# A change to a kernel

A Trainium2 kernel in raw Bass. Each change is traced through the code before it is run; then its result is given, and at the end why.

## The inputs

The reference program's inputs, by name, type and shape:

~~~text
L0_attn_x: float32 [16, 512, 256]
L0_attn_Wq: float32 [256, 256]
L0_attn_bq: float32 [256]
L0_attn_Wk: float32 [256, 256]
L0_attn_bk: float32 [256]
L0_attn_Wv: float32 [256, 256]
L0_attn_bv: float32 [256]
L0_attn_Wo: float32 [256, 256]
L0_ffn_router_w: float32 [8, 256]
L0_ffn_router_b: float32 [8]
L0_ffn_temperature: float32 [1]
L0_ffn_wg: float32 [8, 256, 512]
L0_ffn_wp: float32 [8, 256, 512]
L0_ffn_wo: float32 [8, 512, 256]
~~~

## The kernel

This version passes the check below. Parts that the changes do not touch are left out, as marked.

~~~python
from contextlib import ExitStack
import concourse.bass as bass
from concourse import mybir
ALU = mybir.AluOpType
ACT = mybir.ActivationFunctionType
AX_X = mybir.AxisListType.X
F32 = mybir.dt.float32
U32 = mybir.dt.uint32
BF16 = mybir.dt.bfloat16
P = 128
NEG = -1.0e9
LN_EPS = 1e-5
Q_PART = (0, 0, 1, 0, 2, 1)
K_PART = (0, 1, 0, 2, 0, 1)
PAIRS = len(Q_PART)
MISC = [
    ("q_proj", 1, 0, "act", "cur", (0, 1, 3, 4)),
    ("xn_cols", 0, 1, "act", "routed", (5,)),
    ("xn_cols", 1, 0, "act", "routed", (7,)),
    ("max_rows", 3, 1, "act", "prev", (7,)),
    ("k_proj", 1, 0, "act", "cur", (9, 11, 12, 13)),
    ("router", 0, 1, "dve", "routed", (10,)),
    ("out_rows", 1, 1, "dve", "prev", (13,)),
    ("v_proj", 0, 0, "dve", "cur", (16, 17, 19, 20)),
    ("col_sums", 0, 1, "act", "routed", (21,)),
    ("max_rows", 0, 1, "act", "cur", (24,)),
    ("out_rows", 2, 1, "dve", "prev", (27,)),
    ("v_proj", 1, 0, "dve", "cur", (29, 31, 33, 34)),
    ("col_sums", 1, 1, "act", "routed", (32,)),
    ("x_cols", 0, 1, "act", "next", (35,)),
    ("x_cols", 1, 0, "act", "next", (38,)),
    ("max_rows", 1, 1, "act", "cur", (38,)),
    ("out_rows", 3, 1, "dve", "prev", (40,)),
    ("q_proj", 0, 0, "act", "next", (41, 43, 44, 45)),
    ("col_sums", 2, 1, "act", "routed", (43,)),
    ("att_cols", 0, 1, "act", "prev", (46,)),
    ("k_proj", 0, 0, "act", "next", (47, 48, 49, 51)),
    ("att_cols", 1, 1, "act", "prev", (49,)),
    ("att_out", 0, 1, "dve", "prev", (52, 53, 55, 56)),
    ("ranks", 0, 0, "dve", "routed", (54,)),
    ("att_out", 1, 0, "dve", "prev", (57, 59, 60, 61)),
    ("max_rows", 2, 1, "act", "cur", (58,)),
    ("out_rows", 0, 1, "dve", "cur", (60,)),
]
def same_batch(arg):
    return arg < 3
def present(b, who):
    return {"cur": b < 16, "prev": 0 < b < 17, "next": b < 15, "routed": b > 1}[who]
def bank_of(name, arg):
    return next(bank for n, a, bank, _, _, _ in MISC if (n, a) == (name, arg))
def jobs_before(b, name, arg):
    n = 0
    for other, a, bank, _, who, _ in MISC:
        if (other, a) == (name, arg):
            return n
        if bank == bank_of(name, arg) and present(b, who):
            n += 1
    raise ValueError(name)
def jobs_in(b, bank):
    return sum(1 for _, _, bk, _, who, _ in MISC if bk == bank and present(b, who))
def filled(b, name, arg):
    bank = bank_of(name, arg)
    if isinstance(b, int):
        return sum(jobs_in(i, bank) for i in range(b)) + jobs_before(b, name, arg) + 1
    ahead = jobs_in(0, bank) + jobs_in(1, bank) - 2 * jobs_in(2, bank)
    return b * jobs_in(2, bank) + (ahead + jobs_before(2, name, arg) + 1)
def build(nc, x, Wq, bq, Wk, bk, Wv, bv, Wo, router_w, router_b, temperature, wg, wp, wo, out, dbg=None):
    B, N, E = x.shape
    H, D = 16, E // 16
    NE, _, FF = wg.shape
    KT = E // P
    TT = N // P
    GROUPS, GH = 4, 4
    STEP = GH * TT
    UNITS = GROUPS * STEP
    QROWS = PAIRS * D
    MASK_ROW = QROWS
    MAX_ROW = QROWS + 2
    SROWS = MAX_ROW + 3
    K_LAST, K_FIRST, MINUS, Q_FIRST, Q_LAST = range(5)
    BATCH_TILES = B * TT
    SCALE = float(D) ** -0.5
    J = BATCH_TILES
    TOP = 2
    REGION = B * N + P
    MIN_TILES = TOP * B * N // P
    NT = (TOP * B * N + NE * (P - 1)) // P
    ROW = E + 2
    ITERS = 3
    IOTAS = 9
    ROUTE_START = 12
    PERIOD = 11
    FT = FF // P
    assert out.shape[0] == B * N + P
    assert (B, TT, KT, H) == (16, 4, 2, 16)
    with ExitStack() as ctx:
        def sb(name, shape, dt):
            return ctx.enter_context(nc.sbuf_tensor(name, shape, dt))
        def psum(name, shape, dt):
            return ctx.enter_context(nc.psum_tensor(name, shape, dt))
        def sem(name):
            return ctx.enter_context(nc.semaphore(name))
# ... lines 103 to 111 left out
        xin = sb("xin", [P, TT, E], F32)
# ... lines 113 to 126 left out
        mxparts = sb("mxparts", [P, 2, TT, 3, GH], BF16)
# ... lines 128 to 148 left out
        sc = sb("sc", [P, TT, NE], F32)
        ex = sb("ex", [P, TT, NE], F32)
        row_red = sb("row_red", [P, TT], F32)
        row_log = sb("row_log", [P, TT], F32)
        col_red = sb("col_red", [P, 2, NE], F32)
        col_log = sb("col_log", [P, NE], F32)
        gates = sb("gates", [P, TT, NE], F32)
        match = sb("match", [P, TT, NE], F32)
        sel = sb("sel", [P, TOP, TT, NE], F32)
        chosen = sb("chosen", [P, TT + 1, NE], F32)
        topv = sb("topv", [P, TOP, TT], F32)
        slotf = sb("slotf", [P, TT, NE], F32)
        posf = sb("posf", [P, TOP, TT], F32)
# ... lines 162 to 190 left out
        slots_d = nc.dram_tensor("slots_scratch", (NE * REGION + (NT - MIN_TILES + 1) * P, ROW), F32, kind="Internal").ap()
# ... lines 192 to 208 left out
        s1_full, s1_read = sem("s1_full"), sem("s1_read")
# ... lines 210 to 214 left out
        job_read = [sem("job_read0"), sem("job_read1")]
        split_step = sem("split_step")
        parts_set = [sem("parts_set0"), sem("parts_set1")]
        msplit_step = sem("msplit_step")
        mhigh_set = sem("mhigh_set")
# ... lines 220 to 222 left out
        base_set = sem("base_set")
        base_stored = sem("base_stored")
        tinv_set = sem("tinv_set")
        less_row_max, row_exp_set = sem("less_row_max"), sem("row_exp_set")
        row_sum_set, row_log_set = sem("row_sum_set"), sem("row_log_set")
        part_max_set, col_max_set = sem("part_max_set"), sem("col_max_set")
        less_col_max, col_exp_set = sem("less_col_max"), sem("col_exp_set")
        balanced, gates_set = sem("balanced"), sem("gates_set")
        route_const = sem("route_const")
        iota_set = sem("iota_set")
        route_chain = sem("route_chain")
        dve_chain = sem("dve_chain")
        sel_set = sem("sel_set")
# ... lines 236 to 255 left out
        def is_reg(v):
            return not isinstance(v, int)
        def wait(eng, s, v):
            if is_reg(v) or v > 0:
                eng.wait_ge(s, v)
        def wait_apart(eng, s, v):
            wait(eng, s, v)
            if is_reg(v):
                eng.sem_inc(passed, 1)
        def here(b, who):
            return True if is_reg(b) else present(b, who)
        def over_batches(eng, body):
            for b in range(3):
                body(b)
            with eng.Fori(3, B - 1) as b:
                body(b)
            for b in range(B - 1, B + 2):
                body(b)
        def emptied(b, at, engine):
            return [(n, a) for n, a, _, e, who, places in MISC
                    if places[-1] + 1 == at and e == engine and here(b, who)]
        def wait_other(eng, sems, b, name, arg, bank):
            if bank_of(name, arg) != bank:
                wait(eng, sems[bank_of(name, arg)], filled(b, name, arg))
        def wait_job(eng, b, name, arg):
            wait(eng, job_full[bank_of(name, arg)], filled(b, name, arg))
        @block.tensor
        def _(pe):
            def mm(o, l, r, start=True, stop=True):
                return nc.tensor.matmul(o, l, r, start=start, stop=stop)
# ... lines 286 to 371 left out
            def score_max(b, g, s):
                n = b * UNITS + g * STEP + s
                h, t = GH * g + s // TT, s % TT
                if s == 0:
                    pe.wait_ge(stack_placed[g], (b + 1) * 16 * 2 * PAIRS)
                    if not is_reg(b) and b == 0:
                        pe.wait_ge(edges_placed, 16 * 7)
                wait(pe, s1_read, n - 1)
                mm(s1[:, s % 2, :], qst[0:MAX_ROW, h, t * P:(t + 1) * P], kst[0:MAX_ROW, h, :]).then_inc(s1_full, 1)
            def score_keys(b, g, u):
                n = b * UNITS + g * STEP + u
                h, t = GH * g + u % GH, u // GH
                if u == 0:
                    pe.wait_ge(max_placed[g], (b + 1) * 16 * 3)
                wait(pe, exp_done, n - {0: 1, 1: 4, 2: 4}.get(u, 3) + 1)
                mm(s2[:, u % 3, :], kst[0:SROWS, h, t * P:(t + 1) * P], qst[0:SROWS, h, :]).then_inc(s2_full, 1)
            def weigh_values(b, g, t):
                pe.wait_ge(exp_done, b * UNITS + g * STEP + GH * (t + 1))
                if t == 0:
                    wait(pe, o_read, b * GROUPS + g)
                    name = ("v_proj", g // 2)
                    vb = b
                    wait(pe, job_read[bank_of(*name)], filled(vb, *name))
                for j in range(GH):
                    last = mm(pv[32 * j:32 * j + 32, :], vau[:, t, GH * g + j, :], prob[:, t % 2, j, :],
                              t == 0, t == TT - 1)
                last.then_inc(pv_part, 1)
            def body(b):
                for step in range(GROUPS):
                    g2 = (step + 2) % GROUPS
                    b2 = b if step >= 2 else b - 1
                    g3 = (step + 1) % GROUPS
                    b3 = b if step >= 3 else b - 1
                    do2 = here(b, "cur" if step >= 2 else "prev")
                    do3 = here(b, "cur" if step >= 3 else "prev")
                    for s in range(STEP):
                        if here(b, "cur"):
                            score_max(b, step, s)
                        if do2:
                            score_keys(b2, g2, s)
                        if s == 2 and do3:
                            weigh_values(b3, g3, TT - 1)
                        if s in (6, 10, 14) and do2:
                            weigh_values(b2, g2, (s - 6) // 4)
                        for name, arg, _, _, who, places in MISC:
                            if STEP * step + s in places and here(b, who):
                                job(b, name, arg, places.index(STEP * step + s), len(places))
# ... lines 419 to 433 left out
            def turn_in(i):
                pe.wait_ge(tin_loaded, 16 * (i + 1))
                wait(pe, tinT_read, i)
                for e in range(KT):
                    last = nc.tensor.transpose(tile_t[:, e * P:(e + 1) * P], tin[:, e * P:(e + 1) * P], ident[:, :])
                last.then_inc(tinT_full, 1)
            def up(i, w, o, expert, full, read):
                pe.wait_ge(tinT_read, i + 1)
                wait(pe, read, i)
                for e in range(KT):
                    last = nc.tensor.matmul(o, tinT[:, e, :], w[:, bass.ds(expert * KT + e, 1), :],
                                            start=e == 0, stop=e == KT - 1)
                last.then_inc(full, 1)
            def turn_hidden(i):
                pe.wait_ge(h_set, i + 1)
                wait(pe, hT_read, i)
                for f in range(FT):
                    last = nc.tensor.transpose(tile_hT[:, f * P:(f + 1) * P], hsb[:, f * P:(f + 1) * P], ident[:, :])
                last.then_inc(hT_full, 1)
            def down(i, expert):
                pe.wait_ge(hT_read, i + 1)
                wait(pe, y_read, i)
                for f in range(FT):
                    last = nc.tensor.matmul(tile_y, hT[:, f, :], wos[:, bass.ds(expert * FT + f, 1), :],
                                            start=f == 0, stop=f == FT - 1)
                last.then_inc(y_full, 1)
# ... lines 460 to 485 left out
        def _(act):
            def copy(o, i):
                return nc.scalar.activation(o, i, ACT.Copy)
# ... lines 489 to 507 left out
            for e in range(KT):
                act.wait_ge(w_turned, 10 + e)
                copy(xc[:, e, :], s1[:, e, :]).then_inc(w_copied, 1)
            def project_out(qk, m, src, dst):
                scale = SCALE if qk == 0 else 1.0
                return nc.scalar.activation(dst, src, ACT.Identity, bias=bias[:, m, qk:qk + 1], scale=scale)
            for qk in range(2):
                act.wait_ge(w_turned, 12 + qk)
                project_out(qk, 0, misc[:, qk, :], qk32[:, qk, 0, :])
                project_out(qk, 0, misc[:, qk, :], parts[:, 0, qk, 0, :]).then_inc(w_copied, 1)
            def job(b, name, arg):
                bank = bank_of(name, arg)
# ... lines 520 to 538 left out
                elif name == "att_cols":
                    if is_reg(b) or b > 1:
                        wait_other(act, job_full, b - 1, "att_out", 1, bank)
                    last = copy(attc[:, arg, :], src)
                elif name == "xn_cols":
                    if is_reg(b) or b > 2:
                        wait_other(act, job_full, b - 1, "router", 0, bank)
                    last = copy(xnc[:, arg, :], src)
                elif name == "col_sums":
                    last = nc.scalar.activation(col_log[:, :], src[:, 0:NE], ACT.Ln)
                last.then_inc(job_read[bank], 1)
            def exps(b, g, u):
                n = b * UNITS + g * STEP + u
                t = u // GH
                act.wait_ge(s2_full, n + 1)
                if u % GH == 0:
                    wait(act, pv_part, (b * GROUPS + g) * TT + t - 1)
                nc.scalar.activation(prob[:, t % 2, u % GH, :], s2[:, u % 3, :], ACT.Exp).then_inc(exp_done, 1)
            def outputs(b, g):
                n = b * GROUPS + g
                act.wait_ge(pv_part, (n + 1) * TT)
                pg = (g - 1) % GROUPS
                pb = b if g else b - 1
                it = pb + 1 if pg else pb
                if is_reg(n) or n > 0:
                    wait(act, job_full[bank_of("out_rows", pg)], filled(it, "out_rows", pg))
                copy(o32[:, :], pv[:, :]).then_inc(o_read, 1)
            def route(n, at):
                at -= ROUTE_START
                it = at // PERIOD
                if 0 <= it < ITERS:
                    if at % PERIOD == 1:
                        act.wait_ge(less_row_max, n * ITERS + it + 1)
                        nc.scalar.activation(ex[:, :, :], sc[:, :, :], ACT.Exp).then_inc(row_exp_set, 1)
                    if at % PERIOD == 3:
                        act.wait_ge(row_sum_set, n * ITERS + it + 1)
                        nc.scalar.activation(row_log[:, :], row_red[:, :], ACT.Ln).then_inc(row_log_set, 1)
                    if at % PERIOD == 7:
                        act.wait_ge(less_col_max, n * ITERS + it + 1)
                        nc.scalar.activation(ex[:, :, :], sc[:, :, :], ACT.Exp).then_inc(col_exp_set, 1)
                elif at == PERIOD * ITERS + 1:
                    act.wait_ge(balanced, n + 1)
                    nc.scalar.activation(gates[:, :, :], sc[:, :, :], ACT.Exp).then_inc(gates_set, 1)
            def body(b):
                for step in range(GROUPS):
                    g2 = (step + 2) % GROUPS
                    b2 = b if step >= 2 else b - 1
                    g3 = (step + 1) % GROUPS
                    b3 = b if step >= 3 else b - 1
                    for s in range(STEP):
                        if here(b, "cur" if step >= 2 else "prev"):
                            exps(b2, g2, s)
                        if s == 3 and here(b, "cur" if step >= 3 else "prev"):
                            outputs(b3, g3)
                        if here(b, "routed"):
                            route(b - 2, STEP * step + s)
                        for name, arg in emptied(b, STEP * step + s, "act"):
                            job(b, name, arg)
            over_batches(act, body)
            def tile(i, first=False, last=False):
                if not last:
                    act.wait_ge(g_full, i + 1)
                    wait(act, h_set, i)
                    nc.scalar.activation(gsb[:, :], s1[:, 0, :], ACT.Relu).then_inc(g_read, 1)
                if not first:
                    act.wait_ge(hT_full, i)
                    wait(act, y_full, i - 1)
                    copy(hT[:, :, :], s2[:, 0, :].rearrange("p (f n) -> p f n", f=FT)).then_inc(hT_read, 1)
            tile(0, first=True)
            tile(1)
# ... lines 609 to 612 left out
        def _(dve):
            nc.vector.memset(vau[:, :, :, D:2 * D], 1.0).then_inc(const_set, 1)
            nc.vector.memset(nhalf[:, :], -0.5).then_inc(const_set, 1)
            tt, ts, red = nc.vector.tensor_tensor, nc.vector.tensor_scalar, nc.vector.tensor_reduce
            def along(a):
                return a.unsqueeze(2).broadcast_to([P, TT, NE])
            def per_expert(a):
                return a.unsqueeze(1).broadcast_to([P, TT, NE])
            def ln_statistics(which, src, b, tiles):
                if 0 in tiles:
                    wait(dve, ln_done[which], b * TT)
                for t in tiles:
                    nc.vector.bn_stats(stats[:, which, t, :], src[:, t, :]).then_inc(ln_stats[which], 1)
            def ln_means(which, b):
                for t in range(TT):
                    wait_apart(dve, ln_stats[which], b * TT + t + 1)
                    nc.vector.bn_aggr(mv[:, which, t, :], stats[:, which, t, :]).then_inc(ln_mean[which], 1)
            def ln_apply(which, dst, src, b, tiles):
                dve.wait_ge(ln_rstd[which], b + 1)
                for t in tiles:
                    nc.vector.tensor_scalar(dst[:, t, :], src[:, t, :], mv[:, which, t, 0:1], rstd[:, which, t:t + 1],
                                            ALU.subtract, ALU.mult).then_inc(ln_done[which], 1)
            def job(b, name, arg):
                bank = bank_of(name, arg)
# ... lines 637 to 645 left out
                elif name == "out_rows":
# ... lines 647 to 649 left out
                    if is_reg(b) or b > 1 or (arg, b) not in ((0, 0),):
                        wait(dve, job_read[bank_of("out_rows", pa)], filled(it, "out_rows", pa))
                    nc.vector.reciprocal(rden[:, :, :], rows[:, :, :, D]).then_inc(rden_set, 1)
                    dve.wait_ge(rden_set, bb * GROUPS + arg + 1)
                    if arg == 0 and (is_reg(bb) or bb > 0):
# ... lines 655 to 668 left out
                elif name == "ranks":
                    tt(slotf[:, :, :], src[:, 0:TT * NE].rearrange("p (t n) -> p t n", t=TT),
                       per_expert(next_slot[:, :]), ALU.add).then_inc(slotf_set, 1)
                    dve.wait_ge(slotf_set, b - 1)
                    last = tt(next_slot[:, :], next_slot[:, :], src[:, TT * NE:(TT + 1) * NE], ALU.add)
                last.then_inc(job_read[bank], 1)
            routed = [0]
            ROUTE_LINKS = 29
            def route(n, at):
                def link(ins):
                    routed[0] += 1
                    ins.then_inc(route_chain, 1)
                    dve.wait_ge(route_chain, n * ROUTE_LINKS + routed[0])
                at -= ROUTE_START
                if at == 0:
                    routed[0] = 0
                    wait(dve, job_read[bank_of("router", 0)], filled(n + 2, "router", 0))
                    link(ts(sc[:, :, :], sc[:, :, :], tinv[:, 0:1], None, ALU.mult))
                it = at // PERIOD
                if at % PERIOD == 0 and 0 < it <= ITERS:
                    wait(dve, job_read[bank_of("col_sums", it - 1)], filled(n + 2, "col_sums", it - 1))
                    last = tt(sc[:, :, :], sc[:, :, :], per_expert(col_log[:, :]), ALU.subtract)
                    if it < ITERS:
                        link(last)
                    else:
                        last.then_inc(balanced, 1)
                if 0 <= it < ITERS:
                    done = n * ITERS + it + 1
                    if at % PERIOD == 0:
                        link(red(row_red[:, :], sc[:, :, :], AX_X, ALU.max))
                        tt(sc[:, :, :], sc[:, :, :], along(row_red[:, :]), ALU.subtract).then_inc(less_row_max, 1)
                    if at % PERIOD == 2:
                        dve.wait_ge(row_exp_set, done)
                        red(row_red[:, :], ex[:, :, :], AX_X, ALU.add).then_inc(row_sum_set, 1)
                    if at % PERIOD == 4:
                        dve.wait_ge(row_log_set, done)
# ... lines 705 to 707 left out
                    if at % PERIOD == 6:
                        dve.wait_ge(col_max_set, done)
                        tt(sc[:, :, :], sc[:, :, :], per_expert(col_red[:, 1, :]), ALU.subtract).then_inc(less_col_max, 1)
                if at == 18:
                    wait(dve, srow_placed[1], 16 * TT * n)
                    nc.vector.tensor_copy(srow[:, 1, :, 0:E], srow[:, 0, :, 0:E]).then_inc(srow_set, 1)
                if at == 35:
                    dve.wait_ge(gates_set, n + 1)
                    link(red(row_red[:, :], gates[:, :, :], AX_X, ALU.add))
                    link(ts(row_red[:, :], row_red[:, :], 1e-8, None, ALU.add))
                    link(nc.vector.reciprocal(row_red[:, :], row_red[:, :]))
                    link(tt(gates[:, :, :], gates[:, :, :], along(row_red[:, :]), ALU.mult))
                if at in (36, 38):
                    c = (at - 36) // 2
                    if c:
                        link(nc.vector.scalar_tensor_tensor(out=gates[:, :, :], in0=sel[:, 0, :, :], scalar=-4.0,
                                                            in1=gates[:, :, :], op0=ALU.mult, op1=ALU.add))
                    link(red(topv[:, c, :], gates[:, :, :], AX_X, ALU.max))
                    link(tt(match[:, :, :], gates[:, :, :], along(topv[:, c, :]), ALU.is_equal))
                if at in (37, 39):
                    c = (at - 37) // 2
                    link(tt(match[:, :, :], match[:, :, :], per_expert(rev[:, :]), ALU.mult))
                    link(red(row_red[:, :], match[:, :, :], AX_X, ALU.max))
                    link(tt(sel[:, c, :, :], along(row_red[:, :]), per_expert(rev[:, :]), ALU.is_equal))
                if at == 40:
                    tt(chosen[:, 0:TT, :], sel[:, 0, :, :], sel[:, 1, :, :], ALU.add).then_inc(sel_set, 1)
                if at == 41:
                    link(tt(row_red[:, :], topv[:, 0, :], topv[:, 1, :], ALU.add))
                    link(ts(row_red[:, :], row_red[:, :], 1e-8, None, ALU.add))
                    link(nc.vector.reciprocal(row_red[:, :], row_red[:, :]))
                    tt(srow[:, :, :, E + 1], topv[:, :, :], row_red[:, :].unsqueeze(1).broadcast_to([P, TOP, TT]),
                       ALU.mult).then_inc(srow_set, 1)
                    ts(srow[:, :, :, E], srow[:, :, :, E], float(N), None, ALU.add).then_inc(srow_set, 1)
                if at == 44:
                    dve.wait_ge(slotf_set, n + 1)
                    link(tt(sel[:, :, :, :], sel[:, :, :, :],
                            slotf[:, :, :].unsqueeze(1).broadcast_to([P, TOP, TT, NE]), ALU.mult))
                    link(red(posf[:, :, :], sel[:, :, :, :], AX_X, ALU.add))
                    nc.vector.tensor_copy(sidx[:, :, :], posf[:, :, :]).then_inc(srow_set, 1)
                    assert routed[0] == ROUTE_LINKS
            def maxima(b, g, s):
                n = b * UNITS + g * STEP + s
                if s == 0:
                    wait(dve, mparts_set, b * GROUPS + g - 1)
                dve.wait_ge(s1_full, n + 1)
                nc.vector.tensor_reduce(mx[:, g % 2, s % TT, s // TT:s // TT + 1], s1[:, s % 2, :], AX_X, ALU.max)\
                    .then_inc(s1_read, 1)
            def body(b):
                for step in range(GROUPS):
                    for s in range(STEP):
                        if here(b, "cur"):
                            maxima(b, step, s)
                        at = (step, s)
                        if here(b, "next"):
                            if at == (0, 5):
                                dve.wait_ge(x_loaded, 16 * (b + 2))
                            if at in ((0, 5), (0, 7)):
                                ln_statistics(0, xin, b + 1, ((0, 1) if s == 5 else (2, 3)))
                            if at == (0, 9):
                                ln_means(0, b + 1)
                            if at in ((1, 7), (1, 11)):
                                ln_apply(0, xin, xin, b + 1, ((0, 1) if s == 7 else (2, 3)))
                        if here(b, "prev"):
                            if at in ((3, 10), (3, 15)):
                                i = (s - 10) // 5
                                wait(dve, job_read[bank_of("att_out", i)], filled(b, "att_out", i))
                                ln_statistics(1, xres, b - 1, (2 * i, 2 * i + 1))
                        if here(b, "routed"):
                            if at == (0, 0):
                                ln_means(1, b - 2)
                            if at == (0, 2):
                                if is_reg(b) or b > 2:
                                    dve.wait_ge(srow_placed[0], 16 * TT * (b - 2))
                                    dve.wait_ge(base_set, b - 2)
                                    wait(dve, job_full[bank_of("xn_cols", 1)], filled(b - 1, "xn_cols", 1))
                                ln_apply(1, xn, xres, b - 2, range(TT))
                        if here(b, "routed"):
                            route(b - 2, STEP * step + s)
                        for name, arg in emptied(b, STEP * step + s, "dve"):
                            job(b, name, arg)
# ... lines 788 to 793 left out
            dve.wait_ge(tinv_set, 1)
            nc.vector.reciprocal(tinv[:, :], tinv[:, :]).then_inc(tinv_set, 1)
            dve.wait_ge(tinv_set, 2)
            dve.wait_ge(iota_set, IOTAS)
            over_batches(dve, body)
            count = [0]
            def link(ins):
                count[0] += 1
                ins.then_inc(dve_chain, 1)
                dve.wait_ge(dve_chain, count[0])
            wait(dve, job_read[bank_of("ranks", 0)], filled(B + 1, "ranks", 0))
            link(ts(padf[:, :], next_slot[:, :], pidx[:, 0:1], None, ALU.add))
            nc.vector.tensor_copy(padu[:, :], padf[:, :]).then_inc(pads_set, 1)
            n_e = count1[:, :]
            link(tt(n_e, next_slot[0:1, :], regoff[0:1, :], ALU.subtract))
# ... lines 809 to 825 left out
            def turn_out(i):
                dve.wait_ge(tinT_full, i + 1)
                nc.vector.tensor_copy(meta[:, 0, :], tin[:, E:E + 2]).then_inc(meta_taken, 1)
                nc.vector.tensor_copy(tinT[:, :, :], s2[:, 2, 0:KT * P].rearrange("p (k n) -> p k n", k=KT))\
                    .then_inc(tinT_read, 1)
# ... lines 831 to 862 left out
        def _(pool):
# ... lines 864 to 876 left out
            def rsqrt(which, b):
                wait_apart(pool, ln_mean[which], TT * (b + 1))
                nc.gpsimd.tensor_scalar(varp[:, which, :], mv[:, which, :, 1], LN_EPS, None, ALU.add)\
                    .then_inc(ln_varp[which], 1)
                wait_apart(pool, ln_varp[which], b + 1)
                nc.gpsimd.tensor_tensor(rstd[:, which, :], varp[:, which, :], nhalf[:, :], ALU.pow)\
                    .then_inc(ln_rstd[which], 1)
            def split_rest(value, hi, mid, lo, left, step_sem, done, n):
                nc.gpsimd.tensor_tensor(left, value, hi, ALU.subtract).then_inc(step_sem, 1)
                wait_apart(pool, step_sem, 2 * n + 1)
                nc.gpsimd.tensor_copy(mid, left).then_inc(step_sem, 1)
                wait_apart(pool, step_sem, 2 * n + 2)
                nc.gpsimd.tensor_tensor(lo, left, mid, ALU.subtract).then_inc(done, 1)
            def split_qk(b, m, qk):
                n = 4 * b + 2 * m + qk
                if is_reg(n) or n > 0:
                    if qk == 1:
                        wait_apart(pool, parts_set[m], 2 * b + 1)
                    elif m == 1:
                        wait_apart(pool, parts_set[0], 2 * b + 2)
                    else:
                        wait_apart(pool, parts_set[1], 2 * b)
                hi, mid, lo = (parts[:, m, qk, i, :] for i in range(3))
                split_rest(qk32[:, qk, m, :], hi, mid, lo, rest[:, :], split_step, parts_set[m], n)
            def split_max(b, g):
                n = GROUPS * b + g
                value = mx[:, g % 2, :, :]
                hi, mid, lo = (mxparts[:, g % 2, :, i, :] for i in range(3))
                if is_reg(n) or n > 1:
                    pg, it = {0: (2, b - 1), 1: (3, b), 2: (0, b), 3: (1, b)}[g]
                    wait_apart(pool, job_full[bank_of("max_rows", pg)], filled(it, "max_rows", pg))
                wait_apart(pool, mparts_set, n)
                wait_apart(pool, s1_read, b * UNITS + STEP * (g + 1))
                nc.gpsimd.tensor_copy(hi, value).then_inc(mhigh_set, 1)
                wait_apart(pool, mhigh_set, n + 1)
                split_rest(value, hi, mid, lo, mxleft[:, :, :], msplit_step, mparts_set, n)
            pool.wait_ge(const_set, 2)
            rsqrt(0, 0)
            for qk in range(2):
                pool.wait_ge(w_copied, 12 + qk)
                split_qk(0, 0, qk)
            def scatter(n, c):
                if c == 0:
                    wait_apart(pool, srow_set, 4 * (n + 1))
                for t in range(TT):
                    nc.gpsimd.indirect_dma_start(slots_d, bass.IndirectOffsetOnAxis(ap=sidx[:, c, t:t + 1], axis=0),
                                                 srow[:, c, t, :], None).then_inc(srow_placed[c], 16)
            def body(b):
                for at in range(GROUPS * STEP):
                    if at == 1 and here(b, "routed"):
                        rsqrt(1, b - 2)
                    if at == 2 and here(b, "prev"):
                        split_max(b - 1, 3)
                    if at == 4 and here(b, "routed"):
                        wait_apart(pool, ln_done[1], TT * (b - 1))
                        nc.gpsimd.tensor_tensor(xres[:, :, :], xres[:, :, :], xn[:, :, :], ALU.add).then_inc(base_set, 1)
                    if at in (6, 18) and here(b, "cur"):
                        qk, name = ((0, "q_proj"), (1, "k_proj"))[(at - 6) // 12]
                        wait_apart(pool, job_read[bank_of(name, 1)], filled(b, name, 1))
                        split_qk(b, 1, qk)
                    if at == 13 and here(b, "next"):
                        rsqrt(0, b + 1)
                    if at in (17, 28, 39) and here(b, "routed"):
                        it = (at - ROUTE_START) // PERIOD
                        wait_apart(pool, part_max_set, (b - 2) * ITERS + it + 1)
                        nc.gpsimd.partition_all_reduce(col_red[:, 1, :], col_red[:, 0, :], P, bass.bass_isa.ReduceOp.max)\
                            .then_inc(col_max_set, 1)
                    if at in (22, 33, 51) and here(b, "cur"):
                        split_max(b, at // STEP - 1)
                    if at in (47, 53) and here(b, "next"):
                        qk, name = ((0, "q_proj"), (1, "k_proj"))[(at - 47) // 6]
                        wait_apart(pool, job_read[bank_of(name, 0)], filled(b, name, 0))
                        split_qk(b + 1, 0, qk)
                    if at in (57, 61) and here(b, "routed"):
                        scatter(b - 2, 0 if at == 57 else 1)
            nc.gpsimd.memset(ones[:, :], 1.0).then_inc(route_const, 1)
            nc.gpsimd.memset(padrow[:, :], 0.0).then_inc(route_const, 1)
# ... lines 954 to 968 left out
            for e in range(NE):
                nc.gpsimd.indirect_dma_start(slots_d, bass.IndirectOffsetOnAxis(ap=padu[:, e:e + 1], axis=0),
                                             padrow[:, :], None).then_inc(pad_placed, 16)
            def add(i):
                wait_apart(pool, y_read, i + 1)
                wait_apart(pool, y_read_meta, i + 1)
                wait_apart(pool, y_added, 16 * i)
                nc.gpsimd.indirect_dma_start(out, bass.IndirectOffsetOnAxis(ap=yidx[:, :], axis=0), ysb[:, :], None,
                                             compute_op=ALU.add).then_inc(y_added, 16)
            pool.wait_ge(base_stored, 16 * (B + 1))
            add(0)
# ... lines 980 to 983 left out
        def _(sp):
            def rows(t, b):
                return t[bass.ds(b * N, N), :].rearrange("(t p) e -> p t e", p=P)
# ... lines 987 to 1007 left out
            def place_stack(b, g):
                m, half = g // 2, g % 2
                wait_apart(sp, s2_full, (b - 1) * UNITS + (g + 1) * STEP)
                for qk, (dst, pick) in enumerate(((qst, Q_PART), (kst, K_PART))):
                    wait_apart(sp, parts_set[m], 2 * b + 1 + qk)
                    for c in range(PAIRS):
                        sp.dma_start(dst[c * D:(c + 1) * D, GH * g:GH * (g + 1), :],
                                     parts[64 * half:64 * half + 64, m, qk, pick[c], :]).then_inc(stack_placed[g], 16)
            def place_max(b, g):
                it = b + 1 if g == 3 else b
                wait_apart(sp, job_read[bank_of("max_rows", g)], filled(it, "max_rows", g))
                for i in range(3):
                    sp.dma_start(qst[MAX_ROW + i:MAX_ROW + i + 1, GH * g:GH * (g + 1), :],
                                 mrows[GH * i:GH * (i + 1), :]).then_inc(max_placed[g], 16)
            def body(b):
                if here(b, "next"):
                    if is_reg(b) or b > 0:
                        wait_apart(sp, job_full[bank_of("x_cols", 1)], filled(b - 1, "x_cols", 1))
                    else:
                        sp.wait_ge(w_turned, 11)
                    sp.dma_start(xin[:, :, :], rows(x_flat, b + 1)).then_inc(x_loaded, 16)
                if here(b, "cur"):
                    place_stack(b, 1)
                if here(b, "prev"):
                    place_max(b - 1, 3)
                if here(b, "routed"):
                    wait_apart(sp, base_set, b - 1)
                    sp.dma_start(rows(out, b - 2), xres[:, :, :]).then_inc(base_stored, 16)
                if here(b, "cur"):
                    place_stack(b, 2)
                    place_max(b, 0)
                if here(b, "prev"):
                    wait_apart(sp, base_stored, 16 * b)
                    sp.dma_start(xres[:, :, :], rows(x_flat, b - 1)).then_inc(xres_loaded, 16)
                if here(b, "cur"):
                    place_stack(b, 3)
                    place_max(b, 1)
                if here(b, "next"):
                    place_stack(b + 1, 0)
                if here(b, "cur"):
                    place_max(b, 2)
            place_stack(0, 0)
            sp.dma_start(wgs[:, :, :], wg.rearrange("n (k p) f -> p (n k) f", p=P)).then_inc(up_loaded, 16)
            sp.dma_start(wps[:, :, :], wp.rearrange("n (k p) f -> p (n k) f", p=P)).then_inc(up_loaded, 16)
            sp.wait_ge(iota_set, IOTAS)
            for i in range(8):
                sp.dma_start(slots_d[NE * REGION + i * P:NE * REGION + (i + 1) * P, :], padrow[:, :]).then_inc(beyond_placed, 16)
# ... lines 1055 to 1063 left out
            def load_tile(i):
                if is_reg(i) or i > 0:
                    wait_apart(sp, tinT_full, i)
                    wait_apart(sp, meta_taken, i)
                slot = sp.value_load(tabu[0:1, 0, bass.ds(i, 1)], min_val=0, max_val=slots_d.shape[0] - P)
                sp.dma_start(tin[:, :], slots_d[bass.ds(slot, P), :]).then_inc(tin_loaded, 16)
# ... lines 1070 to 1074 left out
_INS = ["x", "Wq", "bq", "Wk", "bk", "Wv", "bv", "Wo"]
_FFN = ["router_w", "router_b", "temperature", "wg", "wp", "wo"]
def kernel(**inputs):
# ... lines 1078 to 1083 left out
    for name in ["L0_attn_" + n for n in _INS] + ["L0_ffn_" + n for n in _FFN]:
        a = _np.ascontiguousarray(inputs[name])
        arrays[f"in_{name}"] = a
        args.append(nc.dram_tensor(f"in_{name}", a.shape, _mybir.dt.from_np(a.dtype), kind="ExternalInput").ap())
    shape = inputs["L0_attn_x"].shape
    tokens = shape[0] * shape[1]
    args.append(nc.dram_tensor("out_0", (tokens + P, shape[2]), _mybir.dt.float32, kind="ExternalOutput").ap())
# ... lines 1091 to 1094 left out
~~~

## The check

Each version is built for the chip and then run in the instruction-level simulator with its race detector on. The run must end, and the outputs must be finite and agree with the reference within bounds. A version can fail by a data race, a semaphore race, a deadlock, NaN or inf, wrong values, a read of memory that it has not written, or a refusal by the build. The simulator fills memory that was never written with NaN and refuses most reads of bytes that still belong to an earlier tile.

## Change 1, to the kernel above

~~~diff
--- before.py
+++ after.py
@@ -15,13 +15,13 @@
 PAIRS = len(Q_PART)
 MISC = [
     ("q_proj", 1, 0, "act", "cur", (0, 1, 3, 4)),
-    ("xn_cols", 0, 1, "act", "routed", (5,)),
+    ("max_rows", 3, 1, "act", "prev", (3,)),
+    ("xn_cols", 0, 1, "act", "routed", (6,)),
     ("xn_cols", 1, 0, "act", "routed", (7,)),
-    ("max_rows", 3, 1, "act", "prev", (7,)),
-    ("k_proj", 1, 0, "act", "cur", (9, 11, 12, 13)),
     ("router", 0, 1, "dve", "routed", (10,)),
+    ("k_proj", 1, 0, "act", "cur", (11, 12, 13, 15)),
     ("out_rows", 1, 1, "dve", "prev", (13,)),
-    ("v_proj", 0, 0, "dve", "cur", (16, 17, 19, 20)),
+    ("v_proj", 0, 0, "dve", "cur", (19, 20, 21, 23)),
     ("col_sums", 0, 1, "act", "routed", (21,)),
     ("max_rows", 0, 1, "act", "cur", (24,)),
     ("out_rows", 2, 1, "dve", "prev", (27,)),
@@ -29,18 +29,18 @@
     ("col_sums", 1, 1, "act", "routed", (32,)),
     ("x_cols", 0, 1, "act", "next", (35,)),
     ("x_cols", 1, 0, "act", "next", (38,)),
-    ("max_rows", 1, 1, "act", "cur", (38,)),
-    ("out_rows", 3, 1, "dve", "prev", (40,)),
+    ("out_rows", 3, 1, "dve", "prev", (38,)),
+    ("max_rows", 1, 1, "act", "cur", (40,)),
     ("q_proj", 0, 0, "act", "next", (41, 43, 44, 45)),
     ("col_sums", 2, 1, "act", "routed", (43,)),
     ("att_cols", 0, 1, "act", "prev", (46,)),
     ("k_proj", 0, 0, "act", "next", (47, 48, 49, 51)),
     ("att_cols", 1, 1, "act", "prev", (49,)),
-    ("att_out", 0, 1, "dve", "prev", (52, 53, 55, 56)),
-    ("ranks", 0, 0, "dve", "routed", (54,)),
-    ("att_out", 1, 0, "dve", "prev", (57, 59, 60, 61)),
-    ("max_rows", 2, 1, "act", "cur", (58,)),
-    ("out_rows", 0, 1, "dve", "cur", (60,)),
+    ("max_rows", 2, 1, "act", "cur", (52,)),
+    ("ranks", 0, 1, "dve", "routed", (54,)),
+    ("att_out", 0, 0, "dve", "prev", (54, 55, 56, 57)),
+    ("att_out", 1, 1, "dve", "prev", (57, 59, 60, 61)),
+    ("out_rows", 0, 0, "dve", "cur", (60,)),
 ]
 def same_batch(arg):
     return arg < 3
@@ -152,6 +152,7 @@
         row_log = sb("row_log", [P, TT], F32)
         col_red = sb("col_red", [P, 2, NE], F32)
         col_log = sb("col_log", [P, NE], F32)
+        col_sum = sb("col_sum", [P, 2, NE], F32)
         gates = sb("gates", [P, TT, NE], F32)
         match = sb("match", [P, TT, NE], F32)
         sel = sb("sel", [P, TOP, TT, NE], F32)
@@ -226,6 +227,7 @@
         less_row_max, row_exp_set = sem("less_row_max"), sem("row_exp_set")
         row_sum_set, row_log_set = sem("row_sum_set"), sem("row_log_set")
         part_max_set, col_max_set = sem("part_max_set"), sem("col_max_set")
+        col_log_set, col_inv_set = sem("col_log_set"), sem("col_inv_set")
         less_col_max, col_exp_set = sem("less_col_max"), sem("col_exp_set")
         balanced, gates_set = sem("balanced"), sem("gates_set")
         route_const = sem("route_const")
@@ -546,6 +548,9 @@
                     last = copy(xnc[:, arg, :], src)
                 elif name == "col_sums":
                     last = nc.scalar.activation(col_log[:, :], src[:, 0:NE], ACT.Ln)
+                    if arg == ITERS - 1:
+                        last.then_inc(col_log_set, 1)
+                        last = copy(col_sum[:, 0, :], src[:, 0:NE])
                 last.then_inc(job_read[bank], 1)
             def exps(b, g, u):
                 n = b * UNITS + g * STEP + u
@@ -576,7 +581,10 @@
                     if at % PERIOD == 7:
                         act.wait_ge(less_col_max, n * ITERS + it + 1)
                         nc.scalar.activation(ex[:, :, :], sc[:, :, :], ACT.Exp).then_inc(col_exp_set, 1)
-                elif at == PERIOD * ITERS + 1:
+                elif at == PERIOD * ITERS:
+                    act.wait_ge(col_log_set, n + 1)
+                    nc.scalar.activation(col_sum[:, 1, :], col_log[:, :], ACT.Exp, scale=-1.0).then_inc(col_inv_set, 1)
+                elif at == PERIOD * ITERS + 2:
                     act.wait_ge(balanced, n + 1)
                     nc.scalar.activation(gates[:, :, :], sc[:, :, :], ACT.Exp).then_inc(gates_set, 1)
             def body(b):
@@ -673,7 +681,7 @@
                     last = tt(next_slot[:, :], next_slot[:, :], src[:, TT * NE:(TT + 1) * NE], ALU.add)
                 last.then_inc(job_read[bank], 1)
             routed = [0]
-            ROUTE_LINKS = 29
+            ROUTE_LINKS = 31
             def route(n, at):
                 def link(ins):
                     routed[0] += 1
@@ -685,13 +693,16 @@
                     wait(dve, job_read[bank_of("router", 0)], filled(n + 2, "router", 0))
                     link(ts(sc[:, :, :], sc[:, :, :], tinv[:, 0:1], None, ALU.mult))
                 it = at // PERIOD
-                if at % PERIOD == 0 and 0 < it <= ITERS:
+                if at % PERIOD == 0 and 0 < it < ITERS:
                     wait(dve, job_read[bank_of("col_sums", it - 1)], filled(n + 2, "col_sums", it - 1))
-                    last = tt(sc[:, :, :], sc[:, :, :], per_expert(col_log[:, :]), ALU.subtract)
-                    if it < ITERS:
-                        link(last)
-                    else:
-                        last.then_inc(balanced, 1)
+                    link(tt(sc[:, :, :], sc[:, :, :], per_expert(col_log[:, :]), ALU.subtract))
+                if at == PERIOD * ITERS + 1:
+                    wait(dve, job_read[bank_of("col_sums", ITERS - 1)], filled(n + 2, "col_sums", ITERS - 1))
+                    dve.wait_ge(col_inv_set, n + 1)
+                    link(tt(col_sum[:, 1, :], col_sum[:, 0, :], col_sum[:, 1, :], ALU.mult))
+                    link(nc.vector.scalar_tensor_tensor(out=col_log[:, :], in0=col_sum[:, 1, :], scalar=-1.0,
+                                                        in1=col_log[:, :], op0=ALU.add, op1=ALU.add))
+                    tt(sc[:, :, :], sc[:, :, :], per_expert(col_log[:, :]), ALU.subtract).then_inc(balanced, 1)
                 if 0 <= it < ITERS:
                     done = n * ITERS + it + 1
                     if at % PERIOD == 0:
@@ -711,21 +722,21 @@
                 if at == 18:
                     wait(dve, srow_placed[1], 16 * TT * n)
                     nc.vector.tensor_copy(srow[:, 1, :, 0:E], srow[:, 0, :, 0:E]).then_inc(srow_set, 1)
-                if at == 35:
+                if at == 36:
                     dve.wait_ge(gates_set, n + 1)
                     link(red(row_red[:, :], gates[:, :, :], AX_X, ALU.add))
                     link(ts(row_red[:, :], row_red[:, :], 1e-8, None, ALU.add))
                     link(nc.vector.reciprocal(row_red[:, :], row_red[:, :]))
                     link(tt(gates[:, :, :], gates[:, :, :], along(row_red[:, :]), ALU.mult))
-                if at in (36, 38):
-                    c = (at - 36) // 2
+                if at in (37, 39):
+                    c = (at - 37) // 2
                     if c:
                         link(nc.vector.scalar_tensor_tensor(out=gates[:, :, :], in0=sel[:, 0, :, :], scalar=-4.0,
                                                             in1=gates[:, :, :], op0=ALU.mult, op1=ALU.add))
                     link(red(topv[:, c, :], gates[:, :, :], AX_X, ALU.max))
                     link(tt(match[:, :, :], gates[:, :, :], along(topv[:, c, :]), ALU.is_equal))
-                if at in (37, 39):
-                    c = (at - 37) // 2
+                if at in (38, 40):
+                    c = (at - 38) // 2
                     link(tt(match[:, :, :], match[:, :, :], per_expert(rev[:, :]), ALU.mult))
                     link(red(row_red[:, :], match[:, :, :], AX_X, ALU.max))
                     link(tt(sel[:, c, :, :], along(row_red[:, :]), per_expert(rev[:, :]), ALU.is_equal))
@@ -765,11 +776,11 @@
                                 ln_statistics(0, xin, b + 1, ((0, 1) if s == 5 else (2, 3)))
                             if at == (0, 9):
                                 ln_means(0, b + 1)
-                            if at in ((1, 7), (1, 11)):
-                                ln_apply(0, xin, xin, b + 1, ((0, 1) if s == 7 else (2, 3)))
+                            if at in ((1, 2), (1, 5)):
+                                ln_apply(0, xin, xin, b + 1, ((0, 1) if s == 2 else (2, 3)))
                         if here(b, "prev"):
-                            if at in ((3, 10), (3, 15)):
-                                i = (s - 10) // 5
+                            if at in ((3, 11), (3, 15)):
+                                i = (s - 11) // 4
                                 wait(dve, job_read[bank_of("att_out", i)], filled(b, "att_out", i))
                                 ln_statistics(1, xres, b - 1, (2 * i, 2 * i + 1))
                         if here(b, "routed"):
@@ -923,10 +934,10 @@
                                                  srow[:, c, t, :], None).then_inc(srow_placed[c], 16)
             def body(b):
                 for at in range(GROUPS * STEP):
+                    if at == 0 and here(b, "prev"):
+                        split_max(b - 1, 3)
                     if at == 1 and here(b, "routed"):
                         rsqrt(1, b - 2)
-                    if at == 2 and here(b, "prev"):
-                        split_max(b - 1, 3)
                     if at == 4 and here(b, "routed"):
                         wait_apart(pool, ln_done[1], TT * (b - 1))
                         nc.gpsimd.tensor_tensor(xres[:, :, :], xres[:, :, :], xn[:, :, :], ALU.add).then_inc(base_set, 1)
@@ -941,10 +952,10 @@
                         wait_apart(pool, part_max_set, (b - 2) * ITERS + it + 1)
                         nc.gpsimd.partition_all_reduce(col_red[:, 1, :], col_red[:, 0, :], P, bass.bass_isa.ReduceOp.max)\
                             .then_inc(col_max_set, 1)
-                    if at in (22, 33, 51) and here(b, "cur"):
+                    if at in (22, 33, 48) and here(b, "cur"):
                         split_max(b, at // STEP - 1)
-                    if at in (47, 53) and here(b, "next"):
-                        qk, name = ((0, "q_proj"), (1, "k_proj"))[(at - 47) // 6]
+                    if at in (48, 54) and here(b, "next"):
+                        qk, name = ((0, "q_proj"), (1, "k_proj"))[(at - 48) // 6]
                         wait_apart(pool, job_read[bank_of(name, 0)], filled(b, name, 0))
                         split_qk(b + 1, 0, qk)
                     if at in (57, 61) and here(b, "routed"):
@@ -1042,10 +1053,9 @@
                 if here(b, "cur"):
                     place_stack(b, 3)
                     place_max(b, 1)
+                    place_max(b, 2)
                 if here(b, "next"):
                     place_stack(b + 1, 0)
-                if here(b, "cur"):
-                    place_max(b, 2)
             place_stack(0, 0)
             sp.dma_start(wgs[:, :, :], wg.rearrange("n (k p) f -> p (n k) f", p=P)).then_inc(up_loaded, 16)
             sp.dma_start(wps[:, :, :], wp.rearrange("n (k p) f -> p (n k) f", p=P)).then_inc(up_loaded, 16)
~~~

### Trace

1. Hunks in order.
 - MISC: places and order move. `att_out 0`, `out_rows 0` go to bank 0; `att_out 1`, `ranks` go to bank 1.
 - `col_sum` [P,2,NE] F32 is new, and so are semaphores `col_log_set`, `col_inv_set`.
 - ACT `col_sums`: for arg 2, the Ln increments `col_log_set`, and a copy to `col_sum[:,0,:]` increments `job_read`.
 - ACT `route`: Exp of -`col_log` at 33; gates Exp moves from 34 to 35.
 - `ROUTE_LINKS` goes from 29 to 31.
 - DVE `route`: last column subtraction moves from 33 to 34, with two linked operations before it.
 - DVE gate steps: 35 to 36, (36,38) to (37,39), (37,39) to (38,40).
 - DVE body: `ln_apply(0)` at (1,2),(1,5); statistics at (3,11),(3,15).
 - Pool: `split_max(b-1,3)` at 0, `split_max(b,2)` at 48, `split_qk` at 48 and 54.
 - SP: `place_max(b,2)` before `place_stack(b+1,0)`.

2. Do jobs of one bank overlap, or leave MISC order? Bank 0 runs q_proj1 0-4, xn_cols1 7, k_proj1 11-15, v_proj0 19-23, v_proj1 29-34, x_cols1 38, q_proj0 41-45, k_proj0 47-51, att_out0 54-57, out_rows0 60. Bank 1 runs 3, 6, 10, 13, 21, 24, 27, 32, 35, 38, 40, 43, 46, 49, 52, 54, then att_out1 57-61. Both are ascending and disjoint, so `jobs_before` counts the real issue order.

3. Does the register form of `filled` stay right? It sums `jobs_in(0)+jobs_in(1)+(b-2)*jobs_in(2)`. For b from 3 to 14 every class is present, and `filled(b - 1, ...)` at b=3 gives batch 2, also full. Bodies 15 to 17 take the integer branch. The counts follow the new banks.

4. Bank change and elided waits. `wait_other(act, job_full, b - 1, "att_out", 1, bank)` now emits nothing, since att_cols and att_out1 share bank 1. Can ACT overwrite `attc` while att_out still reads it? A `job_full[1]` value for att_cols0 of batch b lies above att_out1 of b-1. At place 57 att_out0 comes first in MISC, so all its matmuls precede att_out1's last; the Trainium skill's TensorE page states that MATMULs complete in program order. That closes it, granted the job's leading `wait_job`, which is among the omitted lines. The PE side of these jobs is omitted too.

5. PE progress around the swap. At 54 `ranks` needs `sel_set` (DVE at 52) and bank 1 emptied of max_rows2 (ACT at 53). att_out0 needs k_proj0 emptied (ACT at 52). att_out1 at 57 needs ranks emptied by DVE at 55; DVE at 55 needs only PE's 54 and `s1_full` of 55. out_rows0 at 60 needs att_out0's DVE job at 58. Each dependency points backwards.

6. DVE statistics. (3,11) is position 59, i=(11-11)//4=0, after the job at 58; (3,15) is 63, i=1, after the job at 62. Left at the old (3,10), the read would have been traced before its own engine's job at 58 and blocked; the move avoids that.

7. New column correction. ACT at 44 does `activation(col_log[:, :], src[:, 0:NE], ACT.Ln)` then `col_log_set`; the copy gives `job_read`. At 45 it waits `col_log_set, n+1`, an increment made earlier by the same engine, then writes `col_sum[:, 1, :]` and increments `col_inv_set`. DVE at 46 waits both, so both halves of `col_sum` and `col_log` are written before the first read. For n=0 the threshold is 1; for n=15 it is 16.

8. Can DVE overwrite `col_log` under ACT's Exp? The Exp's own completion is `col_inv_set`, waited for first. Can the next batch's Ln overwrite `col_log` under DVE's last read? That subtraction increments `balanced`, and ACT waited `balanced, n + 1` at 47, before its next col_sums at 22. The same wait protects `col_sum`.

9. Same-engine reads on DVE: product, correction and subtraction form a chain; both intermediates are inside `link`, which waits `route_chain`. Link count: 29 plus 2 is 31; the old last subtraction used `balanced` and was never a link, and iterations 1 and 2 still link once each. The assert holds by difference from the passing count.

10. Arithmetic: L + (s·exp(-L) - 1) is one Newton step towards ln s. `in0 + -1.0 + in1` writes exactly that. With s positive and L close, the factor is near 1; values get closer, not further. Operands are all SBUF fp32 except the ACT copy from PSUM, legal on that engine. `sc` keeps its earlier readers ordered: ACT's column Exp leads through `col_exp_set` to the PE sum to `job_read`, which DVE waits on (the PE link being omitted).

11. Gate sequence: gates_set at 47 on ACT, DVE normalises at 48. Then 49 topv0/match, 50 sel0, 51 uses `sel[:, 0]` and finds topv1, 52 sel1. In the same position `at == 40` adds `chosen` after the linked sel1, being lower in the code. `row_red` is reused only at 53, after links.

12. ACT at 47 waits DVE's 46; could DVE's 46 wait on ACT beyond 47? It needs `s1_full` of 46, and PE's `score_keys` there needs exps of 43. No cycle.

13. `ln_apply(0)` at 18 and 21: indices s==2 gives (0,1), s==5 gives (2,3). It waits `ln_rstd[0]` at b+2, produced by pool at 13, whose inputs are DVE means at 9. Pool before 13 waits at the latest for DVE 2 and ACT 5. The pieces are read at 35 and later.

14. Pool `split_max(b-1,3)` at 0 needs `s1_read` b·64 (DVE 63 of the previous body), max_rows1 filled (40) and `mparts_set`; its value is used at PE 3. `split_max(b,2)` at 48 (48//16-1=2) needs `s1_read` of 48 maxima, from position 47, and max_rows0 filled at 24. Overwritten `mxparts` halves are guarded by these `job_full` waits. `mx` is guarded by `wait(dve, mparts_set, b * GROUPS + g - 1)`. `split_qk` indices (48-48)//6=0 and (54-48)//6=1 wait ACT's 46 and 52. k_proj1 ends at 15, ACT 16, pool waits at 18.

15. SP swap: `place_max(b,2)` needs ACT 53, which depends on pool 48 and PE 52; none of them needs `stack_placed[0]` of b+1, first wanted at PE 64. Does its write of qst MAX rows for group 2 race with `score_keys(b-1,2)`? `place_stack(b,2)` earlier on SP waited `s2_full` at (b-1)·64+48, which closes it.

16. out_rows3 at 38: ACT `outputs` at 35 after PE weighs at 34; its DVE job is at 39, before att_cols at 46. DVE's guard before rewriting the attention rows for arg 0 is omitted and not guessed at.

17. Tail: `filled(B + 1, "ranks", 0)` with `bank_of` follows ranks to bank 1. Omitted tail lines might depend on a bank; nothing printed does.

18. Weighing: no fault appears in printed lines. The riskiest new access is DVE's rewrite of `col_log` between ACT's Exp and the next Ln; `dve.wait_ge(col_inv_set, n + 1)` and `act.wait_ge(balanced, n + 1)` close it. Residual doubt lies in omitted job guards after the bank swap. The forecast is a pass.

Verdict before the run: it passes the check (chance of passing: 85 in 100).

### Result

The version passed the check.

## Why change 1 passed

A near version failed with a data race:

~~~text
RaceCondition: Single-core race (core 0)
READ(mxparts) without proper synchronization with prior op WRITE(mxparts) which is Pool instruction #52, but this READ is only synchronized with Pool instructions through #50.
Prior Instruction I-6948 :  PL TensorCopy wait:S[s1_read]>=32 out=[dt.bfloat16@mxparts_set+48:[[96, 128], [12, 4], [1, 4]]] in=[dt.float32@mx_set+16:[[32, 128], [1, 16]]]  update:S[mhigh_set]++1
Current Instruction I-6950 :  PL TensorTensor wait:S[mhigh_set]>=2 out=[dt.float32@mxleft_set:[[16, 128], [1, 16]]] in=[dt.float32@mx_set+16:[[32, 128], [1, 16]], dt.bfloat16@mxparts_set+48:[[96, 128], [12, 4], [1, 4]]] op=AluOpType.subtract  update:S[msplit_step]++1
~~~

From that version to this one:

~~~diff
--- before.py
+++ after.py
@@ -953,8 +953,8 @@
                         nc.gpsimd.partition_all_reduce(col_red[:, 1, :], col_red[:, 0, :], P, bass.bass_isa.ReduceOp.max)\
                             .then_inc(col_max_set, 1)
-                    if at in (22, 33, 47) and here(b, "cur"):
+                    if at in (22, 33, 48) and here(b, "cur"):
                         split_max(b, at // STEP - 1)
-                    if at in (47, 53) and here(b, "next"):
-                        qk, name = ((0, "q_proj"), (1, "k_proj"))[(at - 47) // 6]
+                    if at in (48, 54) and here(b, "next"):
+                        qk, name = ((0, "q_proj"), (1, "k_proj"))[(at - 48) // 6]
                         wait_apart(pool, job_read[bank_of(name, 0)], filled(b, name, 0))
                         split_qk(b + 1, 0, qk)
~~~

The easiest place to break is the moved `split_max`. Its group number comes from its position: `split_max(b, at // STEP - 1)` with `STEP` 16. At 22, 33 and 48 this gives groups 0, 1 and 2.

The near version had 47, and 47 // 16 - 1 = 1, so group 1 was split twice and group 2 never. The message shows this: `s1_read>=32` is 16·(1+1) with b=0, and the output at `mxparts` offset 48 is half g % 2 = 1. The repeated call waits `mhigh_set>=2`, which is n + 1 for n = 1. The first group 1 split had already brought the semaphore there, so the wait could pass before the new `tensor_copy(hi, value)` had written. The subtraction's read was then ordered only through Pool instruction 50, while the write is 52.

The deciding rule, from the code and the message: `wait_apart(pool, mhigh_set, n + 1)` covers the preceding copy only if each n occurs once and in order. At 48, n runs 4b, 4b+1, 4b+2, then `split_max(b - 1, 3)` at 0 of the next body supplies 4b+3. In the separate `split_qk` branch, `(at - 48) // 6` gives 0 and 1 for 48 and 54. The kernel before the change used 51, which also yields group 2. What the near version does on a chip is not run.

The trace in hindsight. The forecast was right. Step 14 decided it: it computed 48//16-1=2 and tied that split to the 48 maxima ready after position 47. It did not follow `mhigh_set`, whose threshold n + 1 is what fails when a group repeats; steps 2 and 3 recounted only the job counters. One clause of step 11 is false: `row_red` is not reused only at 53, since `red(row_red[:, :], match[:, :, :], AX_X, ALU.max)` writes it again at 50 and at 52. Those writes and the reads before them are inside `link`, so the step's conclusion stands. Steps 4, 5, 10, 16 and 17 leaned on left-out lines: the leading job wait, the PE side of the jobs, the DVE guard for the attention rows and the tail. The pass settles for the simulator the doubt about job guards after the bank swap; it settles nothing about the chip.

To carry over. When a call is moved in a schedule that derives its index from the position, evaluate the index at the new position and confirm that every n still occurs once and in order, since waits on n + 1 pass early for a repeated n.
